# A change to a kernel

A Trainium2 kernel in Tile. Each change is traced through the code before it is run; then its result is given, and at the end why.

## The kernel

This version passes the check below.

~~~python
import math
from collections import deque
from contextlib import ExitStack
import concourse.bass as bass
import concourse.tile as tile
from concourse import mybir
from concourse.masks import make_identity
from concourse._compat import with_exitstack
F32 = mybir.dt.float32
F32R = mybir.dt.float32r
I32 = mybir.dt.int32
AF = mybir.ActivationFunctionType
ALU = mybir.AluOpType
AX = mybir.AxisListType
PSUM = bass.MemoryType.PSUM
DRAM = bass.MemoryType.DRAM
P = 128
EPS = 1e-6
N_HEADS = 16
NB = 512
def raw(ap):
    return ap.bitcast(F32)
def behind(tc, ins, name: str):
    order = mybir.DependencyInfo(mybir.DependencyClass.NoSync, mybir.DependencyReason.DATA)
    tc.add_manual_dep(ins, name, order, reason="order")
class InOrder:
    def __init__(self, tc, engine):
        self.tc, self.engine, self.before = tc, engine, None
    def __getattr__(self, name):
        call = getattr(self.engine, name)
        def ordered(*args, **kwargs):
            made = call(*args, **kwargs)
            ins = getattr(made, "ins", made)
            if self.before is not None:
                behind(self.tc, ins, self.before)
            self.before = ins.name
            return made
        return ordered
class Filler:
    def __init__(self):
        self.items, self.pieces, self.loaded = deque(), deque(), False
    def add(self, item):
        self.items.append(item)
    def left(self):
        return len(self.pieces) + sum(len(pieces) for _, pieces in self.items)
    def step(self):
        if not self.pieces:
            if not self.items:
                return
            load, pieces = self.items.popleft()
            if not self.loaded:
                load()
            self.pieces.extend(pieces)
            self.loaded = bool(self.items)
            if self.items:
                self.items[0][0]()
        self.pieces.popleft()()
@with_exitstack
def tile_cond_transformer_block(
    ctx: ExitStack,
    tc: tile.TileContext,
    x: bass.AP,
    cond_t: bass.AP,
    mod_w: bass.AP,
    mod_b: bass.AP,
    qk_w: bass.AP,
    vo_w: bass.AP,
    ffn_w: bass.AP,
    out: bass.AP,
):
    nc = tc.nc
    pe = InOrder(tc, nc.tensor)
    dve = InOrder(tc, nc.vector)
    act = InOrder(tc, nc.scalar)
    B, L, D = x.shape
    NF = ffn_w.shape[0]
    C = D // P
    DH = D // N_HEADS
    HG = P // DH
    T = L // P
    NH = L // NB
    TB = NB // P
    NT = B * T
    NBLK = NT // TB
    SCALE = 1.0 / math.sqrt(DH)
    KROWS = 3 * DH
    const = ctx.enter_context(tc.tile_pool(name="const", bufs=1))
    dram = ctx.enter_context(tc.tile_pool(name="dram", bufs=1, space=DRAM))
    keep = ctx.enter_context(tc.tile_pool(name="keep", bufs=2))
    ps = ctx.enter_context(tc.tile_pool(name="ps", bufs=2, space=PSUM))
    ident = const.tile([P, P], F32, tag="ident", name="ident")
    make_identity(nc, ident)
    ones = const.tile([P, DH], F32, tag="ones", name="ones")
    dve.memset(ones, 1.0)
    ssq1 = const.tile([P, NT], F32, tag="ssq1", name="ssq1")
    inv1 = const.tile([P, NT], F32, tag="inv1", name="inv1")
    def dram_tile(shape, name: str):
        return dram.tile(shape, F32, tag=name, name=name)
    x1_d = [dram_tile([P, D], f"x1d{t}") for t in range(NT)]
    ffn_d = [dram_tile([P, 2, 3 * D], f"ffnd{f}") for f in range(NF)]
    mod_d = [dram_tile([B, 2, D], f"modd{n}") for n in range(2)]
    def x_rows(ap: bass.AP, t: int):
        return ap[t // T, (t % T) * P : (t % T + 1) * P, :]
    urgent, lazy, count, clock = [], [], {}, [0]
    def later(call, tiles, slow: bool = False, slots: int = 1):
        (lazy if slow else urgent).append((call, {id(t): t for t in tiles}, clock[0] + slots))
    def run(queue, w):
        queue.remove(w)
        w[0]()
    def fresh(pool, shape, dtype, tag: str, name: str, bufs: int):
        tiles = count.setdefault(tag, [])
        if len(tiles) >= bufs:
            for queue in (urgent, lazy):
                for w in [w for w in queue if id(tiles[-bufs]) in w[1]]:
                    run(queue, w)
        tiles.append(pool.tile(shape, dtype, tag=tag, name=name, bufs=bufs))
        return tiles[-1]
    def bank(name: str, shape=(P, NB)):
        return fresh(ps, list(shape), F32, "w", name, 2)
    def tick():
        clock[0] += 1
        for queue in (urgent, lazy):
            for w in queue:
                if w[2] <= clock[0]:
                    run(queue, w)
                    return
    def flush(until=lambda: False):
        while (urgent or lazy) and not until():
            tick()
    def split(hi, lo, src):
        act.copy(hi, src)
        dve.tensor_tensor(lo, src, raw(hi), ALU.subtract)
    def inverse_rms(r, ssq, name: str):
        n = ssq.shape[1]
        v, w = (const.tile([P, NT], F32, tag=f"rs{k}", name=f"{name}_{k}")[:, :n] for k in range(2))
        dve.tensor_scalar(v, ssq, 1.0 / D, EPS, ALU.mult, ALU.add)
        half = w.bitcast(I32)
        dve.tensor_scalar(half, v.bitcast(I32), 1, None, ALU.logical_shift_right)
        dve.tensor_scalar(r.bitcast(I32), half, -1.0, float(0x5F3759DF), ALU.mult, ALU.add)
        for _ in range(3):
            dve.tensor_tensor(w, r, r, ALU.mult)
            dve.scalar_tensor_tensor(w, w, -0.5, v, ALU.mult, ALU.mult)
            dve.scalar_tensor_tensor(r, w, 1.5, r, ALU.add, ALU.mult)
    def condition(sb, norm: int, b: int, name: str):
        gb = sb.tile([P, 2, D], F32, tag="gb", name=f"gb{name}", bufs=1)
        nc.sync.dma_start(
            out=gb.rearrange("p s d -> p (s d)"),
            in_=mod_d[norm][b : b + 1].rearrange("o s d -> o (s d)").to_broadcast([P, 2 * D]),
        )
        return gb
    def scaled(xt, inv, gb):
        dve.scalar_tensor_tensor(xt, xt, inv, gb[:, 0], ALU.mult, ALU.mult)
        nc.gpsimd.tensor_tensor(xt, xt, gb[:, 1], ALU.add)
    def turned(norm: int, t: int, xn, yh, yl, done: set):
        pt = bank(f"pn{norm}_{t}", (P, C, P))
        for c in range(C):
            pe.transpose(pt[:, c], xn[:, c * P : (c + 1) * P], ident)
        act.copy(yh, pt)
        def rest():
            dve.tensor_tensor(yl, pt, raw(yh), ALU.subtract)
            done.add((norm, t))
        later(rest, (pt,))
    def three(out_ap, wh, wl, mh, ml, first: bool, last: bool):
        pe.matmul(out_ap, wl, mh, start=first, stop=False)
        pe.matmul(out_ap, wh, ml, start=False, stop=False)
        pe.matmul(out_ap, wh, mh, start=False, stop=last)
    turned_t = set()
    def need(norm: int, block: int):
        flush(lambda: all((norm, block * TB + i) in turned_t for i in range(TB)))
    fill = Filler()
    def fill_step():
        tick()
        fill.step()
    phase = ExitStack()
    phase_ps = ExitStack()
    early = ExitStack()
    sb = phase.enter_context(tc.tile_pool(name="sb", bufs=2))
    pj = early.enter_context(tc.tile_pool(name="pj", bufs=2, side="right"))
    ps_st = phase_ps.enter_context(tc.tile_pool(name="ps_st", bufs=2, space=PSUM))
    ps_s = phase_ps.enter_context(tc.tile_pool(name="ps_s", bufs=3, space=PSUM))
    ps_av = phase_ps.enter_context(tc.tile_pool(name="ps_av", bufs=1, space=PSUM))
    EB = 3
    kst = [sb.tile([P, HG, L], F32R, tag=f"kst{i}", name=f"kst{i}", bufs=1) for i in range(2)]
    for k in kst:
        nc.gpsimd.memset(raw(k[KROWS : KROWS + 1]), 1.0)
    qk_d, o_d, v_d = {}, {}, {}
    for b in range(B):
        for h in range(NH):
            o_d[b, h] = dram_tile([P, C, 2, NB], f"od{b}_{h}")
        for hg in range(C):
            for which in range(2):
                qk_d[b, hg, which] = dram_tile([HG * DH, 2, L], f"qkd{b}_{hg}_{which}")
        v_d[b] = dram_tile([P, T, D], f"vd{b}")
    wqk_d = {(i, hg): dram_tile([P, 2 * D], f"wqkd{i}_{hg}") for i in range(2) for hg in range(C)}
    made = set()
    stored = set()
    got = {}
    yT, gbs = {}, {}
    def item_norm(b: int, h: int):
        xt = []
        t0 = b * T + h * TB
        def load():
            if b == 0 and h == 1:
                four = sb.tile([P, HG, NB], F32, tag="acc", name="xt_2", bufs=1)
            for i in range(TB):
                if b == 0 and h == 1:
                    xt.append(four[:, i])
                else:
                    xt.append(pj.tile([P, D], F32, tag="xt", name=f"xt{t0 + i}", bufs=TB))
                nc.sync.dma_start(out=xt[i], in_=x_rows(x, t0 + i))
            if h == 0 and b:
                gbs[b] = condition(pj, 0, b, f"1_{b}")
        def begin():
            yT[b, h] = pj.tile([P, 2, C, NB], F32R, tag="yT", name=f"yT{b}_{h}", bufs=2)
            prepare(0)
            prepare(1)
        def statistics():
            for i in range(TB):
                scr = fresh(sb, [P, D], F32, "stage", f"sq1_{t0 + i}", 2)
                act.activation(scr, xt[i], AF.Square, accum_out=ssq1[:, t0 + i : t0 + i + 1])
            inverse_rms(inv1[:, t0 : t0 + TB], ssq1[:, t0 : t0 + TB], f"ir1_{h}")
        def prepare(i: int):
            assert b == 0 or (b, "inverse") in stored
            scaled(xt[i], inv1[:, t0 + i : t0 + i + 1], gbs[b])
        def one(i: int):
            if i + 2 < TB:
                prepare(i + 2)
            cols = slice(i * P, (i + 1) * P)
            turned(0, t0 + i, xt[i], yT[b, h][:, 0, :, cols], yT[b, h][:, 1, :, cols], turned_t)
        return load, [begin] + [lambda i=i: one(i) for i in range(TB)], statistics
    def item_qk(b: int, hg: int, which: int):
        wt, pp = [], {}
        def load():
            name = f"{b}_{hg}_{which}"
            wt.append(pj.tile([P, 2, C, P], F32R, tag="wqk", name=f"wqk{name}", bufs=2))
            flat = wt[0].rearrange("p s c m -> p (s c m)")
            if (which, hg) in made:
                nc.sync.dma_start(out=raw(flat), in_=wqk_d[which, hg])
            else:
                made.add((which, hg))
                st = fresh(sb, [P, D], F32, "stage", f"st{name}", 2)
                nc.sync.dma_start(out=st, in_=qk_w[which, hg])
                def high():
                    act.copy(flat[:, :D], st)
                    later(low, (st,), True)
                def low():
                    dve.tensor_tensor(flat[:, D:], st, raw(flat[:, :D]), ALU.subtract)
                    nc.sync.dma_start(out=wqk_d[which, hg], in_=raw(flat))
                    stored.add((name, "w"))
                later(high, (st,), True, 4)
                return
            stored.add((name, "w"))
        def piece(h: int, c: int):
            if c == 0:
                pp[h] = bank(f"pqk{b}_{hg}_{which}_{h}")
            need(0, b * NH + h)
            flush(lambda: (f"{b}_{hg}_{which}", "w") in stored)
            w, y = wt[0], yT[b, h]
            three(pp[h], w[:, 0, c], w[:, 1, c], y[:, 0, c], y[:, 1, c], c == 0, c == C - 1)
            if c < C - 1:
                return
            e = fresh(sb, [P, 2, NB], F32R, "e", f"qke{b}_{hg}_{which}_{h}", EB)
            scale = 1.0 if which else SCALE
            act.mul(e[:, 0], pp[h], scale)
            def rest():
                dve.scalar_tensor_tensor(e[:, 1], pp[h], scale, raw(e[:, 0]), ALU.mult, ALU.subtract)
                cols = slice(h * NB, (h + 1) * NB)
                nc.sync.dma_start(out=qk_d[b, hg, which][..., cols], in_=raw(e))
                if h == NH - 1:
                    stored.add((b, hg, which))
            later(rest, (pp[h], e), slots=2)
        return load, [lambda h=h, c=c: piece(h, c) for h in range(NH) for c in range(C)]
    def item_vo(i: int):
        st = {}
        def fetch(c: int):
            if c < C:
                st[c] = fresh(sb, [P, D], F32, "stage", f"stvo{i}_{c}", 2)
                nc.sync.dma_start(out=st[c], in_=vo_w[i, c])
        def load():
            got[i] = keep.tile([P, 2, C, D], F32R, tag="wvo", name=f"wvo{i}", bufs=1)
            fetch(0)
            fetch(1)
        def piece(c: int):
            split(got[i][:, 0, c], got[i][:, 1, c], st[c])
            fetch(c + 2)
        return load, [lambda c=c: piece(c) for c in range(C)]
    def item_v(b: int, t: int):
        pp = []
        def piece(c: int):
            if c == 0:
                pp.append(bank(f"pv{b}_{t}"))
            need(0, b * NH + t // TB)
            wt, y = got[0], yT[b, t // TB]
            cols = slice(t % TB * P, (t % TB + 1) * P)
            three(pp[0], y[:, 0, c, cols], y[:, 1, c, cols], wt[:, 0, c], wt[:, 1, c], c == 0, c == C - 1)
            if c == C - 1:
                ve = fresh(keep, [P, D], F32, "xo", f"ve{b}_{t}", 2)
                act.copy(ve, pp[0])
                nc.sync.dma_start(out=v_d[b][:, t, :], in_=ve)
                if t == T - 1:
                    stored.add((b, "v"))
        return lambda: None, [lambda c=c: piece(c) for c in range(C)]
    def item_out(b: int, t: int):
        o, r, pp = [], [], []
        def load():
            assert (b, t // TB, "o") in stored
            o.append(fresh(keep, [P, C, 2, P], F32R, "ot", f"ot{b}_{t}", 2))
            cols = slice(t % TB * P, (t % TB + 1) * P)
            nc.sync.dma_start(
                out=raw(o[0]).rearrange("p c s n -> p (c s) n"),
                in_=o_d[b, t // TB][:, :, :, cols].rearrange("p c s n -> p (c s) n"),
            )
            r.append(fresh(keep, [P, D], F32, "xo", f"xo{b}_{t}", 2))
            nc.sync.dma_start(out=r[0], in_=x_rows(x, b * T + t))
        def piece(c: int):
            if c == 0:
                pp.append(bank(f"po{b}_{t}"))
            wt = got[1]
            three(pp[0], o[0][:, c, 0], o[0][:, c, 1], wt[:, 0, c], wt[:, 1, c], c == 0, c == C - 1)
            if c == C - 1:
                def rest():
                    dve.tensor_tensor(r[0], pp[0], r[0], ALU.add)
                    nc.sync.dma_start(out=x1_d[b * T + t], in_=r[0])
                    stored.add((b, t, "x1"))
                later(rest, (pp[0], r[0]))
        return load, [lambda c=c: piece(c) for c in range(C)]
    def split_ffn(f: int, a: int):
        st = fresh(sb, [P, D], F32, "stage", f"fst{f}_{a}", 2)
        nc.sync.dma_start(out=st, in_=ffn_w[f, :, a * D : (a + 1) * D])
        def high():
            e = fresh(sb, [P, 2, D], F32R, "e", f"fse{f}_{a}", EB)
            act.copy(e[:, 0], st)
            def low():
                dve.tensor_tensor(e[:, 1], st, raw(e[:, 0]), ALU.subtract)
                nc.sync.dma_start(out=ffn_d[f][:, :, a * D : (a + 1) * D], in_=raw(e))
            later(low, (st, e), True)
        later(high, (st,), True, 7)
    def square(t: int):
        st = fresh(sb, [P, D], F32, "stage", f"xs{t}", 2)
        nc.sync.dma_start(out=st, in_=x_rows(x, t))
        def call():
            act.activation(st, st, AF.Square, accum_out=ssq1[:, t : t + 1])
            if t % T == T - 1:
                cols = slice(t - T + 1, t + 1)
                inverse_rms(inv1[:, cols], ssq1[:, cols], f"ir1_{t}")
                stored.add((t // T, "inverse"))
        later(call, (st,), True, 6)
    units = [(b, hg, h) for b in range(B) for hg in range(C) for h in range(NH)]
    NU = len(units)
    qst, vt = {}, {}
    def load_k(b: int, hg: int):
        assert (b, hg, 1) in stored
        k = kst[(b * C + hg) % 2]
        src = qk_d[b, hg, 1].rearrange("(j p) s n -> s p j n", p=DH)
        for i, s in enumerate((0, 0, 1)):
            nc.sync.dma_start(out=raw(k[i * DH : (i + 1) * DH]), in_=src[s])
    def load_v(b: int, hg: int):
        assert (b, "v") in stored
        vt[b, hg] = sb.tile([P, T, P], F32, tag="vt", name=f"vt{b}_{hg}")
        nc.sync.dma_start(out=vt[b, hg], in_=v_d[b][:, :, hg * P : (hg + 1) * P])
    def load_q(u: int):
        b, hg, h = units[u]
        q = sb.tile([P, HG, NB], F32R, tag="qst", name=f"qst{u}", bufs=3)
        assert (b, hg, 0) in stored
        src = qk_d[b, hg, 0][..., h * NB : (h + 1) * NB].rearrange("(j p) s n -> s p j n", p=DH)
        for i, s in enumerate((0, 1, 0)):
            nc.sync.dma_start(out=raw(q[i * DH : (i + 1) * DH]), in_=src[s])
        qst[u] = q
    nmax = {}
    NM = HG * TB * NH
    LEAD = 3 * HG
    def max_pass(n: int):
        u, n = divmod(n, NM)
        if u >= NU:
            return
        b, hg, _ = units[u]
        if n == 0:
            nmax[u] = sb.tile([P, 2, HG * TB], F32, tag="nmax", name=f"nmax{u}")
        half, j, qt = n % NH, n // NH // TB, n // NH % TB
        s = ps_s.tile([P, NB], F32, tag="s", name=f"s{u}_{n}")
        pe.matmul(
            s,
            qst[u][0:KROWS, j, qt * P : (qt + 1) * P],
            kst[(b * C + hg) % 2][0:KROWS, j, half * NB : (half + 1) * NB],
            start=True,
            stop=True,
        )
        dve.tensor_reduce(nmax[u][:, half, n // NH : n // NH + 1], s, AX.X, ALU.max, negate=True)
        if n == NM - 1:
            nm = sb.tile([P, HG * TB], F32, tag="nm", name=f"nm{u}")
            dve.tensor_tensor(nm, nmax[u][:, 0], nmax[u][:, 1], ALU.min)
            nmax[u] = nm
    def max_rows(u: int):
        pm = bank(f"pm{u}", (P, P))
        pe.transpose(pm[0 : HG * TB], nmax[u], ident)
        row = sb.tile([HG * TB, P], F32R, tag="row", name=f"row{u}")
        act.copy(row, pm[0 : HG * TB])
        nc.sync.dma_start(out=raw(qst[u][KROWS : KROWS + 1]), in_=raw(row))
    probs, accs, avs, recs = {}, {}, {}, {}
    def weights(u: int, k: int, j: int):
        b, hg, _ = units[u]
        if j == 0:
            probs[u, k] = fresh(sb, [P, HG, NB], F32, "prob", f"prob{u}_{k}", 3)
        st = ps_st.tile([P, NB], F32, tag="st", name=f"st{u}_{k}_{j}")
        pe.matmul(
            st,
            kst[(b * C + hg) % 2][0 : KROWS + 1, j, k * P : (k + 1) * P],
            qst[u][0 : KROWS + 1, j, :],
            start=True,
            stop=True,
        )
        act.activation(probs[u, k][:, j], st, AF.Exp)
    summed_t = set()
    POOLED = {k: HG for k in range(T)} | {1: 3, 4: 3, 5: 3, 6: 3, 7: 2}
    def summed(u: int, k: int):
        p = probs[u, k]
        if k == 0:
            return
        if k == 1:
            accs[u] = sb.tile([P, HG, NB], F32, tag="acc", name=f"acc{u}", bufs=1)
        a = accs[u]
        n = POOLED[k]
        before = a if k > 1 else probs[u, 0]
        nc.gpsimd.tensor_tensor(a[:, :n], before[:, :n], p[:, :n], ALU.add)
        for j in range(n, HG):
            def add(j=j):
                dve.tensor_tensor(a[:, j], before[:, j], p[:, j], ALU.add)
                summed_t.add((u, k, j))
            later(add, (before, p), True)
    def weighted(u: int, k: int):
        b, hg, h = units[u]
        if k == 0:
            avs[u] = ps_av.tile([P, NB], F32, tag="av", name=f"av{u}")
        for j in range(HG):
            pe.matmul(
                avs[u][j * DH : (j + 1) * DH],
                vt[b, hg][:, k, j * DH : (j + 1) * DH],
                probs[u, k][:, j],
                start=(k == 0),
                stop=(k == T - 1),
            )
        if k == T - 1:
            a = fresh(keep, [P, NB], F32, "avs", f"avs{u}", 1)
            act.copy(a, avs[u])
            avs[u] = a
    def normalize_sums(u: int):
        flush(lambda: all((u, k, j) in summed_t for k in POOLED for j in range(POOLED[k], HG)))
        pp = bank(f"psum{u}")
        for j in range(HG):
            pe.matmul(pp[j * DH : (j + 1) * DH], ones, accs[u][:, j], start=True, stop=True)
        sums = fresh(keep, [P, NB], F32, "sums", f"sums{u}", 1)
        act.copy(sums, pp)
        few = keep.tile([P, NB // DH], F32, tag="few", name=f"few{u}")
        nc.sync.dma_start(out=few, in_=sums[0:P:DH])
        recs[u] = few
    def normalize_inverse(u: int):
        few = recs[u]
        dve.reciprocal(few, few)
        rd = dram_tile([P, NB // DH], f"rd{u}")
        nc.sync.dma_start(out=rd, in_=few)
        recs[u] = fresh(keep, [P, NB], F32, "sums", f"recb{u}", 1)
        rows = rd.rearrange("(j p) f -> j (p f)", p=DH).unsqueeze(1).to_broadcast([HG, DH, NB])
        nc.sync.dma_start(out=recs[u], in_=rows)
    def normalize(u: int):
        b, hg, h = units[u]
        o, rec = avs[u], recs[u]
        def scale():
            dve.tensor_tensor(o, o, rec, ALU.mult)
            place = (keep, "ot", 2) if u == NU - 1 else (sb, "e", EB)
            e = fresh(place[0], [P, 2, NB], F32R, place[1], f"oe{u}", place[2])
            def high():
                act.copy(e[:, 0], o)
                later(rest, (o, e), True)
            later(high, (o, e), True)
            def rest():
                dve.tensor_tensor(e[:, 1], o, raw(e[:, 0]), ALU.subtract)
                nc.sync.dma_start(out=o_d[b, h][:, hg], in_=raw(e))
                if hg == C - 1:
                    stored.add((b, h, "o"))
        later(scale, (o, rec), True)
    fh, flo, y2T, acc, twice = {}, {}, {}, {}, {}
    pools = {}
    last_lo = [None]
    def load_hi(f: int):
        fh[f] = pools["early" if f < 2 else "late"].tile([P, 3, D], F32R, tag=f"fh{f}", name=f"fh{f}", bufs=1)
        made = nc.sync.dma_start(out=raw(fh[f]).rearrange("p a d -> p (a d)"), in_=ffn_d[f][:, 0])
        if f > 1:
            behind(tc, getattr(made, "ins", made), last_lo[0])
    def load_lo(n: int, f: int):
        lo = pools["early"].tile([P, 2, D], F32R, tag="gl", name=f"gl{n}_{f}")
        made = nc.sync.dma_start(out=raw(lo).rearrange("p a d -> p (a d)"), in_=ffn_d[f][:, 1, : 2 * D])
        last_lo[0] = getattr(made, "ins", made).name
        lo2 = pools["early"].tile([P, D], F32R, tag="ol", name=f"ol{n}_{f}")
        nc.sync.dma_start(out=raw(lo2), in_=ffn_d[f][:, 1, 2 * D :])
        flo[n, f] = lo, lo2
    def item_norm2(n: int):
        xt, got2 = [], {}
        t0 = n * TB
        def load():
            pool = pools["early"]
            for i in range(TB):
                xt.append(fresh(pool, [P, D], F32, "x1", f"x1_{t0 + i}", TB))
                assert (t0 // T, t0 % T + i, "x1") in stored
                nc.sync.dma_start(out=xt[i], in_=x1_d[t0 + i])
            got2["gb"] = condition(pool, 1, n * TB // T, f"2_{n}")
        def begin():
            pool = pools["early"]
            ssq = pool.tile([P, TB], F32, tag="ssq", name=f"ssq2_{n}")
            got2["inv"] = pool.tile([P, TB], F32, tag="inv", name=f"inv2_{n}")
            for i in range(TB):
                scr = pool.tile([P, D], F32, tag="scr", name=f"sq2_{t0 + i}", bufs=1)
                act.activation(scr, xt[i], AF.Square, accum_out=ssq[:, i : i + 1])
            inverse_rms(got2["inv"], ssq, f"ir2_{n}")
            where = pools["late" if n % 2 else "early"]
            y2T[n] = where.tile([P, 2, C, NB], F32R, tag="y2T", name=f"y2T{n}", bufs=1)
            prepare(0)
            prepare(1)
        def prepare(i: int):
            scaled(xt[i], got2["inv"][:, i : i + 1], got2["gb"])
        def one(i: int):
            if i + 2 < TB:
                prepare(i + 2)
            cols = slice(i * P, (i + 1) * P)
            turned(1, t0 + i, xt[i], y2T[n][:, 0, :, cols], y2T[n][:, 1, :, cols], turned_t)
        return (load, [begin]), (lambda: None, [lambda i=i: one(i) for i in range(TB)])
    def load_residual(t: int):
        x1t = fresh(pools["early"], [P, D], F32, "x1", f"xb{t}", TB)
        nc.sync.dma_start(out=x1t, in_=x1_d[t])
        if t % TB < 2:
            twice[t] = pools["late"].tile([P, D], F32, tag="xr", name=f"xr{t}", bufs=2)
        else:
            twice[t] = fresh(keep, [P, D], F32, ("avs", "sums")[t % 2], f"xr{t}", 1)
        nc.sync.dma_start(out=twice[t], in_=x_rows(x, t))
        nc.gpsimd.tensor_tensor(twice[t], twice[t], x1t, ALU.add)
    def hidden(n: int, f: int, h, e):
        parts = []
        need(1, n)
        y = y2T[n]
        lo = flo[n, f][0]
        for a in range(2):
            pp = ps_h.tile([P, NB], F32, tag="h", name=f"ph{n}_{f}_{a}")
            for c in range(C):
                cols = slice(c * P, (c + 1) * P)
                three(pp, fh[f][:, a, cols], lo[:, a, cols], y[:, 0, c], y[:, 1, c], c == 0, c == C - 1)
            parts.append(pp)
        gate, hid = parts
        act.activation(h, gate, AF.Sigmoid)
        dve.tensor_tensor(h, gate, h, ALU.mult)
        dve.tensor_tensor(h, hid, h, ALU.mult)
        act.copy(e[:, 0], h)
        nc.gpsimd.tensor_tensor(e[:, 1], h, raw(e[:, 0]), ALU.subtract)
        return e
    def accumulate(n: int, f: int, e):
        if f == 0:
            acc[n] = [ps_acc.tile([P, D], F32, tag=f"acc{i}", name=f"acc{n}_{i}") for i in range(TB)]
        lo = flo[n, f][1]
        for i in range(TB):
            cols = slice(i * P, (i + 1) * P)
            three(acc[n][i], e[:, 0, cols], e[:, 1, cols], fh[f][:, 2], lo, f == 0, f == NF - 1)
            if f == NF - 1:
                t = n * TB + i
                res = twice.pop(t)
                dve.tensor_tensor(res, acc[n][i], res, ALU.add)
                nc.sync.dma_start(out=x_rows(out, t), in_=res)
    def item_switch():
        def switch():
            early.close()
            pools["early"] = ctx.enter_context(
                tc.tile_pool(name="early", bufs=2, side="right", reuse_waits="tile")
            )
            for f in range(2):
                load_hi(f)
                load_lo(0, f)
        return lambda: None, [switch]
    def both(*calls):
        return lambda: [call() for call in calls]
    def second_norm(n, k, q):
        kq = k[1][:C] + q[1][:C]
        pieces = n[1][:1]
        for i in range(TB):
            pieces += kq[2 * i : 2 * i + 2] + [n[1][1 + i]]
        return pieces + k[1][C:] + q[1][C:]
    def item_next(b: int):
        k, q, n = item_qk(b, C - 1, 1), item_qk(b, C - 1, 0), item_norm(b + 1, 0)
        n2, k2, q2 = item_norm(b + 1, 1), item_qk(b + 1, 0, 1), item_qk(b + 1, 0, 0)
        kq = k[1][C:] + q[1][C:]
        pieces = [both(q[0], k[1][0])] + k[1][1:C] + q[1][:C] + n[1][:1] + kq[:C]
        for i in range(TB):
            pieces += [both(n[1][1 + i], k2[0]) if i == 0 else n[1][1 + i], kq[C + i]]
        then = second_norm(n2, k2, q2)
        pieces[-1] = both(n2[0], pieces[-1])
        return lambda: (k[0](), n[0]()), pieces + [both(q2[0], then[0])] + then[1:]
    condT = const.tile([P, B], F32, tag="condT", name="condT")
    n0, n1, k0, q0 = item_norm(0, 0), item_norm(0, 1), item_qk(0, 0, 1), item_qk(0, 0, 0)
    item_w = item_vo(0)
    modw = sb.tile([P, 4, D], F32, tag="prob", name="modw", bufs=3)
    modb = sb.tile([P, 4, D], F32, tag="prob", name="modb", bufs=3)
    def first_condition():
        cond0 = sb.tile([P, P], F32, tag="cond0", name="cond0", bufs=1)
        dve.tensor_copy(cond0, condT[:, 0:1].to_broadcast([P, P]))
        gbs[0] = pj.tile([P, 2, D], F32, tag="gb", name="gb1_0", bufs=1)
        for s in range(2):
            pm = bank(f"pgb{s}")
            pe.matmul(pm, cond0, modw[:, s], start=True, stop=True)
            dve.tensor_tensor(gbs[0][:, s], pm, modb[:, s], ALU.add)
    n0[0]()
    nc.scalar.dma_start(out=condT, in_=cond_t)
    for n in range(2):
        cols = slice(2 * n, 2 * n + 2)
        flat = slice(2 * n * D, (2 * n + 2) * D)
        queue = nc.sync if n else nc.scalar
        if n:
            n1[0]()
        queue.dma_start(out=modw[:, cols].rearrange("p s d -> p (s d)"), in_=mod_w[:, flat])
        queue.dma_start(
            out=modb[:, cols].rearrange("p s d -> p (s d)"), in_=mod_b[:, flat].to_broadcast([P, 2 * D])
        )
        if n == 0:
            first_condition()
            n0[2]()
    def conditions():
        rows = sb.tile([B, 4, D], F32, tag="prob", name="modr", bufs=3)
        for s in range(4):
            pm = bank(f"pmod{s}")
            pe.matmul(pm[0:B], condT, modw[:, s], start=True, stop=True)
            dve.tensor_tensor(rows[:, s], pm[0:B], modb[0:B, s], ALU.add)
        for n in range(2):
            nc.sync.dma_start(out=mod_d[n], in_=rows[:, 2 * n : 2 * n + 2])
    calls = n0[1] + second_norm(n1, k0, q0)
    calls[0] = both(calls[0], k0[0], n1[2])
    calls[1] = both(calls[1], q0[0])
    calls[4] = both(calls[4], item_w[0])
    for i in range(C):
        calls[8 + 3 * i] = both(calls[8 + 3 * i], item_w[1][i])
    for call in calls:
        tick()
        call()
    flush()
    load_k(0, 0)
    load_q(0)
    for t in range(T):
        fill.add(item_v(0, t))
    for which in (1, 0):
        fill.add(item_qk(0, 1, which))
    load_q(1)
    ahead = 4 * C
    todo = fill.left() - ahead
    for _ in range(ahead):
        fill_step()
    done = 0
    for n in range(NM + LEAD):
        tick()
        max_pass(n)
        if n == NM + 2:
            max_rows(0)
        while done < (n + 1) * todo // (NM + LEAD):
            if done == todo // 2:
                conditions()
            fill_step()
            done += 1
    flush()
    load_v(0, 0)
    for b in range(B):
        if b:
            for t in range(T):
                fill.add(item_v(b, t))
            if b == B - 1:
                fill.add(item_vo(1))
        for hg in range(1 if b else 2, C - 1 if b < B - 1 else C):
            for which in (1, 0):
                fill.add(item_qk(b, hg, which))
        if b < B - 1:
            fill.add(item_next(b))
    fill.add(item_switch())
    for b in range(B - 1):
        for t in range(T):
            fill.add(item_out(b, t))
    begin2, ones2 = item_norm2(0)
    fill.items.insert(len(fill.items) - 2, begin2)
    fill.add(ones2)
    total = fill.left()
    spent = 0
    squares = deque(range(T, NT))
    chunks = deque((f, a) for f in range(NF) for a in range(3))
    for u, (b, hg, h) in enumerate(units):
        nxt = divmod(b * C + hg + 1, C)
        for k in range(T):
            step = u * T + k
            due = -(-(step + 1) * total // (NU * T))
            for j in range(HG):
                tick()
                weights(u, k, j)
                max_pass(step * HG + j + NM + LEAD)
                if j == 1:
                    if u and k == 0:
                        summed(u - 1, T - 1)
                    if u and k == 3:
                        normalize_inverse(u - 1)
                    if u and k == 5:
                        normalize(u - 1)
                    if k == 6 and u + 1 < NU:
                        max_rows(u + 1)
                    if k:
                        weighted(u, k - 1)
                    elif u:
                        weighted(u - 1, T - 1)
                elif spent < due:
                    fill.step()
                    spent += 1
                if u and (k, j) == (1, 3):
                    normalize_sums(u - 1)
                if j == 0 and k:
                    summed(u, k - 1)
                if j == 3 and squares:
                    square(squares.popleft())
                if j == 1 and u >= 4 and chunks and k % 4 == 1:
                    split_ffn(*chunks.popleft())
            if k == 1 and h == 0 and nxt[0] < B:
                load_k(*nxt)
            if k == 2 and h == 1 and nxt[0] < B:
                load_v(*nxt)
            if k == 2 and u + 2 < NU:
                load_q(u + 2)
    summed(NU - 1, T - 1)
    flush()
    weighted(NU - 1, T - 1)
    phase_ps.close()
    ps_h = ctx.enter_context(tc.tile_pool(name="ps_h", bufs=2, space=PSUM, reuse_waits="tile"))
    ps_acc = ctx.enter_context(tc.tile_pool(name="ps_acc", bufs=1, space=PSUM, reuse_waits="tile"))
    def block(n: int, f: int, pool, tags):
        h = fresh(pool, [P, NB], F32, tags[0], f"h{n}_{f}", tags[2])
        e = fresh(pool, [P, 2, NB], F32R, tags[1], f"he{n}_{f}", 2)
        return n, f, hidden(n, f, h, e)
    before = block(0, 0, keep, ("xo", "ot", 2))
    normalize_sums(NU - 1)
    phase.close()
    pools["late"] = late = ctx.enter_context(tc.tile_pool(name="late", bufs=2, reuse_waits="tile"))
    for n in range(NBLK):
        if n == 0:
            begin2, ones2 = item_norm2(1)
            for t in range(TB):
                fill.add(item_out(B - 1, t))
            fill.add(begin2)
            for t in range(TB, T):
                fill.add(item_out(B - 1, t))
            fill.add(ones2)
        elif n + 1 < NBLK:
            begin2, ones2 = item_norm2(n + 1)
            fill.add(begin2)
            fill.add(ones2)
        for f in range(n == 0, NF):
            if n == 0 and f > 1:
                load_hi(f)
            if (n, f) not in flo:
                load_lo(n, f)
            now = block(n, f, *((keep, ("xo", "ot", 2)) if (n, f) == (0, 1) else (late, ("h", "he", 1))))
            if (n, f) == (0, 1):
                normalize_inverse(NU - 1)
            if (n, f) == (0, 3):
                normalize(NU - 1)
            accumulate(*before)
            before = now
            tick()
            if f == NF - 2:
                for i in range(TB):
                    load_residual(n * TB + i)
            if f > 1:
                for _ in range(-(-fill.left() // max(NF - 2 - f, 1))):
                    fill_step()
            if (n, f) == (0, 3):
                flush()
    accumulate(*before)
def kernel(**inputs):
    import numpy as np
    import concourse.bacc as bacc
    from concourse.bass_utils import run_bass_kernel_spmd
    given = {k.removeprefix("L0_cond_"): np.asarray(a) for k, a in inputs.items()}
    x = given["x"]
    D = x.shape[2]
    C = D // P
    NF = given["gate_w"].shape[0] // P
    norms = ("g1", "b1", "g2", "b2")
    def blocks(w, n):
        return w.reshape(n, P, C, P).transpose(0, 3, 2, 1).reshape(n, P, D)
    arrays = {
        "x": x,
        "cond_t": given["cond_256"].T,
        "mod_w": np.concatenate([given[f"{n}w"].T for n in norms], axis=1),
        "mod_b": np.concatenate([given[f"{n}b"] for n in norms])[None],
        "qk_w": np.stack([blocks(given[w], C) for w in ("Wq", "Wk")]),
        "vo_w": np.stack([given[w].T.reshape(C, P, D) for w in ("Wv", "Wo")]),
        "ffn_w": np.concatenate(
            [
                blocks(given["gate_w"], NF),
                blocks(given["hid_w"], NF),
                given["out_w"].reshape(D, NF, P).transpose(1, 2, 0),
            ],
            axis=2,
        ),
    }
    arrays = {f"in_{k}": np.ascontiguousarray(a) for k, a in arrays.items()}
    nc = bacc.Bacc("TRN2", target_bir_lowering=False, num_devices=1)
    args = [
        nc.dram_tensor(k, a.shape, mybir.dt.from_np(a.dtype), kind="ExternalInput").ap() for k, a in arrays.items()
    ]
    args.append(nc.dram_tensor("out", x.shape, F32, kind="ExternalOutput").ap())
    with tile.TileContext(nc, schedule_with_timeline_sim=True) as tc:
        tile_cond_transformer_block(tc, *args)
    return run_bass_kernel_spmd(nc, [arrays], core_ids=[0]).results[0]["out"]
~~~

## The check

Each version is built for the chip and then run in the instruction-level simulator with its race detector on. The run must end, and the outputs must be finite and agree with the reference within bounds. A version can fail by a data race, a semaphore race, a deadlock, NaN or inf, wrong values, a read of memory that it has not written, or a refusal by the build. The simulator fills memory that was never written with NaN and refuses most reads of bytes that still belong to an earlier tile. Tile gives a tile its slot at its first write; tiles of one tag take their slots in the order in which the code first writes them, while other ready work may be reordered; a deadlock over slots is found when the kernel is built.

## Change 1, to the kernel above

~~~diff
--- before.py
+++ after.py
@@ -664,11 +664,15 @@
         if b:
             for t in range(T):
                 fill.add(item_v(b, t))
-            if b == B - 1:
-                fill.add(item_vo(1))
         for hg in range(1 if b else 2, C - 1 if b < B - 1 else C):
             for which in (1, 0):
-                fill.add(item_qk(b, hg, which))
+                item = item_qk(b, hg, which)
+                if (b, hg, which) == (B - 1, 1, 1):
+                    vo = item_vo(1)
+                    for i in range(C):
+                        item[1][2 * i] = both(item[1][2 * i], vo[1][i])
+                    item = both(item[0], vo[0]), item[1]
+                fill.add(item)
         if b < B - 1:
             fill.add(item_next(b))
     fill.add(item_switch())
~~~

### Trace

1. The diff in order.
- It drops `fill.add(item_vo(1))`, four pieces that stood between the V items and the qk items of the last batch.
- In the qk loop, item (B-1, 1, 1) gets `vo[1][i]` attached to its pieces 0, 2, 4, 6, and its load becomes `both(item[0], vo[0])`.
- Touched: tags "stage" (2 slots), "wvo" (1 slot), the act and dve order chains, and `total = fill.left()`, four lower.

2. Is the new item well formed? `both(...)` returns a lambda and `item` stays a (load, list) pair. With C = 4, NH = 2 the qk item has 8 pieces, so indices 0, 2, 4, 6 exist. `got[1]` is set by the load before piece 0 splits into it. The wvo slot frees after the last `item_v` matmul, issued before piece 0. Closed.

3. Is `got[1]` complete before use? `item_out` reads it only after the remaining qk items and the switch. Closed by queue order.

4. Sizes. The setup body is not printed. The code fixes D = 512 (in `item_v` a [P, NB] bank takes the D-wide `wt[:, 0, c]`), HG = 4, DH = 32, T = 8 (two halves in `nmax`, POOLED keys up to 7). B and NF are not printed. `u >= 4` for the chunks, after squares that take (B-1) units, and 3·NF ≤ 2(8B-4) suggest B = 4, NF = 16 (48 ≤ 56, squares in units 0 to 2). The numbers below use that.

5. Fill count. Batch 0: two qk items 16 + `item_next` 42 = 58. Batches 1 and 2: 32 + 32 + 42 = 106 each, giving 270. Batch 3: V 32 gives 302, qk 48 gives 350. Switch 1, outs 96, norm2 5: total 452, formerly 456. NU*T = 256, so the rate per k falls from 1.78125 to 1.765625.

6. Do the asserted deadlines hold? k(3,1) ends at piece 310, step 175; `load_k(3,1)` is at u=24, k=1, step 193. V of batch 3 ends at 302, step 171; `load_v(3,0)` is at step 186. k(1,1) ends at 98, step 55, against step 65. All hold.

7. Stage traffic. The vo load runs when `item_v(3,7)` is popped, at piece 299. `due` is 297 after step 167 and 299 at step 168, so the load falls at step 168 (u=21, k=0), j=2. It allocates st0 and st1, which fill both "stage" slots. Their only readers are `split(..., st[c])` in vo pieces 0 and 1.

8. When does piece 0 run? It rides on piece 303. `due` at step 170 is ceil(171·1.765625) = 302, at step 171 it is 304. So piece 303 runs at step 171, j=0, after that j's `tick()`.

9. Is another stage tile allocated between? `split_ffn` runs at j=1 where k%4==1: step 169 is u=21, k=1, chunk 34 of 48. It allocates F as the third tile and calls `later(high, (st,), True, 7)`. `fresh` checks tiles[-2] = st0, which has no deferred call, so nothing is forced. Ticks follow at (169,2), (169,3), four in step 170, and (171,0): the seventh. F's `high` is due exactly there.

10. Could `high` be delayed past piece 0? `tick` runs urgent calls first, but `item_v` pieces defer nothing. Older lazy adds are two from `summed(u-1, 7)`, already drained; later adds stand behind F in the list. A flush in `normalize_sums` could only bring `high` forward. So `act.copy(e[:, 0], st)` of F is issued before the `act.copy` of st0.

11. Consequence. F's DMA needs a slot; st0 and st1 hold both until their splits run. The `InOrder` act chain puts the st0 copy behind F's copy, F's copy waits for F's DMA, the DMA waits for st0 or st1. That is a closed cycle, and reordering cannot break it because the chain is an explicit edge.

12. Same count before the change: rate 1.78125 puts the load at step 167 and piece 303 at step 169, j=0, ahead of F; piece 1 is at step 170, before `high` at (171,0). That order closes without a cycle, which agrees with the passing version. The spacing of two filler pieces is also wider now for pieces 1 to 3, but the first gap already fails.

13. With B = 2, NF = 8 the rate would be 176/128: load at step 62, piece 0 at step 65, j=0, piece 1 at step 66, before that chunk's `high` at step 67. No cycle there, so the finding leans on the inferred sizes.

14. Weighing: data, shapes and asserts look sound. The one fault is the stage slot cycle through the act chain, which the build would find. The forecast is a deadlock, with the unprinted B and NF as the doubt.

Verdict before the run: it deadlocks (chance of passing: 27 in 100).

### Result

The version deadlocked.

~~~text
DeadlockException: Deadlock detected!
Tile ot0_2_10000 (needed by I-10001, InstDMACopy from kernel.py::309) is waiting for a slot of tag 'ot' of pool 'keep' (bufs=2); all of that tag's slots are held by ot0_0_9854, ot0_1_9899.
Tile wqk3_2_1_8851 (needed by I-8852, InstDMACopy from kernel.py::238) is waiting for a slot of tag 'wqk' of pool 'pj' (bufs=2); all of that tag's slots are held by wqk3_1_0_8638, wqk3_1_1_8520.
Tile fst11_1_8559 (needed by I-8560, InstDMACopy from kernel.py::329) is waiting for a slot of tag 'stage' of pool 'sb' (bufs=2); all of that tag's slots are held by stvo1_0_8523, stvo1_1_8525.
Tile qst24_8997 (needed by I-8998, InstDMACopy from kernel.py::367) is waiting for a slot of tag 'qst' of pool 'sb' (bufs=3); all of that tag's slots are held by qst21_7917, qst22_8267, qst23_8625.
Tile vt3_0_9355 (needed by I-9356, InstDMACopy from kernel.py::360) is waiting for a slot of tag 'vt' of pool 'sb' (bufs=2); all of that tag's slots are held by vt2_2_7915, vt2_3_8623.
Tile xo0_2_10002 (needed by I-10003, InstDMACopy from kernel.py::314) is waiting for a slot of tag 'xo' of pool 'keep' (bufs=2); all of that tag's slots are held by xo0_0_9856, xo0_1_9901.
Tile st21_3_2_8666 (needed by I-8667, InstMatmult from kernel.py::32) is waiting for a slot of tag 'st' of pool 'ps_st' (bufs=2); all of that tag's slots are held by st21_3_0_8632, st21_3_1_8651.
If the tiles on a line above must be live at the same time, raise bufs= for their tag or give some of them another tag.
  line 811, in kernel: with tile.TileContext(nc, schedule_with_timeline_sim=True) as tc:
~~~

## Trying a fix

Steps 9 to 11 found this cycle: fst11_1 is their F, and stvo1_0 and stvo1_1 hold both "stage" slots. One repair is to leave F a slot while a vo tile waits for its split, so here item 1 is to fetch one tile ahead, not two.

~~~diff
--- before.py
+++ after.py
@@ -271,5 +271,5 @@
             later(rest, (pp[h], e), slots=2)
         return load, [lambda h=h, c=c: piece(h, c) for h in range(NH) for c in range(C)]
-    def item_vo(i: int):
+    def item_vo(i: int, ahead: int = 2):
         st = {}
         def fetch(c: int):
@@ -279,9 +279,9 @@
         def load():
             got[i] = keep.tile([P, 2, C, D], F32R, tag="wvo", name=f"wvo{i}", bufs=1)
-            fetch(0)
-            fetch(1)
+            for c in range(ahead):
+                fetch(c)
         def piece(c: int):
             split(got[i][:, 0, c], got[i][:, 1, c], st[c])
-            fetch(c + 2)
+            fetch(c + ahead)
         return load, [lambda c=c: piece(c) for c in range(C)]
     def item_v(b: int, t: int):
@@ -669,5 +669,5 @@
                 item = item_qk(b, hg, which)
                 if (b, hg, which) == (B - 1, 1, 1):
-                    vo = item_vo(1)
+                    vo = item_vo(1, 1)
                     for i in range(C):
                         item[1][2 * i] = both(item[1][2 * i], vo[1][i])
~~~

Each vo piece issues its split before the next fetch, so at most one vo tile and one FFN tile await readers, which fits two slots. FFN chunks come sixteen ticks apart, enough for `high` and `low`. Item 0 keeps depth two, and the piece count is unchanged. The remaining risk is a second cycle that the first hid, likely over tag "e" in the last batch, where the fill rate has shifted. That is a modest doubt. Chance of passing: 85 in 100.

The patched version passed the check.

The run confirms the cure: with one vo tile fetched ahead, the build orders the program and the check passes, though the patched version was not run on a chip. It gives up the second vo fetch in flight; the spreading over qk pieces stays. The doubt over tag "e" did not come true here. Only the depth and its use changed, so no hunk needed a test of its own. Item 0 keeps depth two, before any FFN chunk is requested.

## Why change 1 failed

The deciding rule is the two slots of tag "stage" combined with explicit program-order edges on `act`; the slots are in the code and the message, the edges in the code. Before the change, spacing alone protected these lines: `item_vo(1)` was an item of its own, so its first split was issued before the FFN chunk was requested and its second before that chunk's `high`. Nothing enforced that order.

On a chip. The build stops while the instructions are being ordered, so no program exists and nothing reaches a chip.

The trace in hindsight. Steps 7 to 11 decided it and hold. False in step 6: "V of batch 3 ends at 302, step 171"; `due` reaches 302 at step 170, as step 8 itself says. Also there, "k(1,1) ends at 98, step 55"; 55·1.765625 = 97.11, so piece 98 falls at step 54. Both deadlines still hold.

The sizes in step 4 were inferred from unprinted inputs. `wqk3_2_1` and the pending `st21_3_2` bear out B = 4 and the schedule, closing the doubt of step 13, whose B = 2 case was not run. NF = 16 remains an inference, which the pass of the patched version does not settle.

To carry over. When loads are tied to earlier or later pieces of a filler queue, count every other request for the same tag between the load and its first reader, and check whether that tile's consumer stands ahead of the reader on an engine kept in program order.
